# A change to a kernel

A Trainium2 kernel in raw Bass. Each change is traced through the code before it is run; then its result is given, and at the end why.

## The inputs

From the reference program:

~~~python
kernel_name = 'mk_seq_preln_d1_jaxref_r8_8a84ef'
~~~

The reference program's inputs, by name, type and shape:

~~~text
L0_attn_x: float32 [8, 512, 128]
L0_attn_W_qkv: float32 [384, 128]
L0_attn_b_qkv: float32 [384]
L0_attn_W_proj: float32 [128, 128]
L0_attn_b_proj: float32 [128]
L0_ffn_Wg: float32 [128, 8]
L0_ffn_alpha: float32 [8]
L0_ffn_ln_w: float32 [8, 128]
L0_ffn_ln_b: float32 [8, 128]
L0_ffn_fc1_w: float32 [8, 128, 512]
L0_ffn_fc1_b: float32 [8, 512]
L0_ffn_fc2_w: float32 [8, 512, 128]
L0_ffn_fc2_b: float32 [8, 128]
~~~

## The kernel

This version passes the check below. Parts that the changes do not touch are left out, as marked.

~~~python
import math
from contextlib import ExitStack
import numpy as np
import concourse.bass as bass
from concourse import mybir
F32, BF16, U32, I32 = mybir.dt.float32, mybir.dt.bfloat16, mybir.dt.uint32, mybir.dt.int32
ALU = mybir.AluOpType
ACT = mybir.ActivationFunctionType
AX = mybir.AxisListType
P = 128
EPS = 1e-5
NEG = -3.0e38
PARTS = 3
PART_STEP = (0, 2, 3)
STACKED = ((0, 0, 0, 1, 1, 2), (0, 1, 2, 0, 1, 0))
PRODUCTS = len(STACKED[0])
MAX_ROW = P - PARTS
K1, K2 = MAX_ROW, MAX_ROW + PARTS
HPG = 4
BANKFUL = ((4, 1), (3, 1), (2, 2), (1, 4))
UNIT = tuple((blocks, tuple(range(h, h + n))) for blocks, n in BANKFUL for h in range(0, HPG, n))
UNITS = len(UNIT)
ROW_END = tuple(max(u for u in range(UNITS) if UNIT[u][0] == blocks) for blocks in (4, 3, 2, 1))
PV_ORDER = tuple(sorted(range(len(ROW_END)), key=lambda row: ROW_END[row]))
LAG = 24
PV_LAG = 7
FRONT = {"ln_stats": 1, "ln_agg": 3, "xnT": 8, "q": 10, "k": 13, "v": 30}
APPLY = (6, 6, 6, 6)
SPLIT = ((11, 12, 13, 15), (14, 15, 16, 18))
SECOND_HALF = 23
GROUP = {"max_parts": 11, "maxT": 17}
BACK = {"residual": 25, "o_load": 42, "o_invert": 50, "o_spread": 57, "o_scale": 61,
        "proj": 64}
ROUTE = (("acc_store", 99), ("r_stats1", 100), ("r_agg1", 103), ("r_xf", 107), ("r_stats2", 108), ("xfT", 109),
         ("r_agg2", 112), ("gate", 114), ("r_z", 116), ("r_top", 118), ("r_exp", 119), ("r_copy", 119),
         ("r_comb", 122), ("rank", 124))
DISPATCH = 127
SLOTS = 6
P_RING = 12
CAP = 4096
REGION = CAP + 512
TILE = 512
ROW = 132
ID, GATE = 128, 129
EARLY, EARLY_BATCHES = 5, 6
TILES = 23
Z_RING, W_RING = 4, 3
AUX = 8
def build(nc, x, wqT, wkT, wvT, bq, bk, bv, wpT, bp, wg, alpha, wpack, out):
    B, T, C = x.shape
    E = wg.shape[1]
    F = 4 * C
    D = 8
    H = C // D
    NT = T // P
    NG = H // HPG
    G = B * NG
    NK = F // P
    SCALE = float(D) ** -0.5
    extra = {}
    def at(n, *stage):
        extra.setdefault(n, []).append(stage)
# ... lines 63 to 67 left out
            at(n + APPLY[tile], "ln_apply", b, tile)
# ... lines 69 to 103 left out
    MISC = ("xnT", "q", "k", "v", "maxT", "proj", "xfT", "gate", "rank")
    schedule, unread = [], []
    def read_misc():
        while unread:
            schedule.append(("read", unread.pop()))
    def add(*stages):
        for s in stages:
            if s[0] in MISC:
                read_misc()
                unread.append(s)
            schedule.append(s)
# ... lines 115 to 121 left out
    END = G * UNITS + LAG
# ... lines 123 to 129 left out
        if 0 <= pg < G and pu in ROW_END:
            add(("pv", pg, ROW_END.index(pu)))
        add(*extra.pop(n, []))
    rest = sorted(extra.items())
    late = [s for n, stages in rest for s in stages]
    LATE = {6: {"r_top": 0, "r_exp": 0, "r_copy": 0, "r_comb": 1, "rank": 2, "dispatch": 3},
            7: {"o_load": 2, "o_invert": 4, "o_spread": 5, "o_scale": 7, "proj": 8, "acc_store": 9, "r_stats1": 9,
                "r_agg1": 9, "r_xf": 9, "r_stats2": 9, "xfT": 10, "r_agg2": 9, "gate": 11, "r_z": 11, "r_top": 12,
                "r_exp": 12, "r_copy": 12, "r_comb": 12, "rank": 13, "dispatch": 14}}
    LATE_TABLE = 14
    placed = {}
    for s in late:
        place = LATE_TABLE if s[0] in ("table", "pad_rows") else LATE[s[1]][s[0]]
        placed.setdefault(place, []).append(s)
    add(("load", 0), ("load", 1), ("turn_z", 0))
    for i in range(TILES + 1):
        for place in range(3):
            read_misc()
            if place == 0 and i < TILES:
                add(("fc1", i))
                if i + 2 < TILES and i + 2 != EARLY and i + 2 != EARLY + 1:
                    add(("load", i + 2))
            if place == 1:
                if i + 1 < TILES and i + 1 != EARLY:
                    add(("turn_z", i + 1))
# ... lines 155 to 158 left out
            add(*placed.pop(3 * i + place, []))
        if i == EARLY - 1:
            read_misc()
            add(("load", EARLY), ("load", EARLY + 1), ("turn_z", EARLY))
    read_misc()
    assert not placed
    misc_no = {}
    for s in schedule:
        if s[0] in MISC:
            misc_no[s] = len(misc_no)
# ... lines 169 to 174 left out
    with ExitStack() as ctx:
        def sb(name, shape, dt=F32, life=ctx):
            return life.enter_context(nc.sbuf_tensor(name, shape, dt))
        def sem(name):
            return ctx.enter_context(nc.semaphore(name))
        slots = ctx.enter_context(nc.psum_tensor("slots", [P, SLOTS, 512], F32))
        acc_bank = ctx.enter_context(nc.psum_tensor("acc_bank", [P, 512], F32))
        misc = ctx.enter_context(nc.psum_tensor("misc", [P, 512], F32))
        ident = sb("ident", [P, P])
# ... lines 184 to 188 left out
        expert_ids = sb("expert_ids", [P, 2 * NT, E])
        tri_b = sb("tri_b", [P, P], BF16)
        ones_b = sb("ones_b", [P, P], BF16)
        token_ids = sb("token_ids", [P, B * NT], I32)
        steps_i = sb("steps_i", [P, E], I32)
        multiples = sb("multiples", [P, E])
        tiles_i = sb("tiles_i", [P, TILES], I32)
        tiles_f = sb("tiles_f", [P, TILES])
        upto = sb("upto", [P, E, E])
        region = sb("region", [P, E])
        blank = sb("blank", [P, TILE // P, ROW])
# ... lines 200 to 206 left out
        xt = sb("xt", [P, B * NT, C])
# ... lines 208 to 213 left out
        xfT = sb("xfT", [P, T])
# ... lines 215 to 226 left out
        base = sb("base", [P, E])
# ... lines 228 to 230 left out
        pos = sb("pos", [P, 2, 2 * NT], U32)
        ends = sb("ends", [P, E], I32)
        counts = sb("counts", [P, E])
        over = sb("over", [P, E, E])
        whole = sb("whole", [P, E])
        through = sb("through", [P, E])
        ahead = sb("ahead", [P, E])
# ... lines 238 to 244 left out
        o_dram = nc.dram_tensor("o_dram", [B, NG, P, T], F32, kind="Internal").ap()
        inv_dram = nc.dram_tensor("inv_dram", [B, H, T], F32, kind="Internal").ap()
        z_dram = nc.dram_tensor("z_dram", [E * REGION + TILE, ROW], F32, kind="Internal").ap()
        acc_dram = nc.dram_tensor("acc_dram", [B * T + TILE, C], F32, kind="Internal").ap()
        with ExitStack() as attention:
            def sb_a(name, shape, dt=F32):
                return sb(name, shape, dt, attention)
# ... lines 252 to 266 left out
            o_inv = sb_a("o_inv", [P, T])
        z_in = sb("z_in", [P, Z_RING, TILE // P, ROW])
        w_in = sb("w_in", [P, W_RING, F + NK * C + AUX])
        hdnT = sb("hdnT", [P, 2, TILE])
        hidden = sb("hidden", [P, 2, NK, TILE])
        yT = sb("yT", [P, 2, TILE])
        y = sb("y", [P, 2, TILE // P, C])
        s_x = [sem(f"s_x{b}") for b in range(B)]
        s_wqkv, s_wp, s_small = (sem(n) for n in ("s_wqkv", "s_wp", "s_small"))
        s_pool = sem("s_pool")
# ... lines 277 to 287 left out
        s_free = sem("s_free")
# ... lines 289 to 303 left out
        s_sel, s_pos, s_copy, s_table = sem("s_sel"), sem("s_pos"), sem("s_copy"), sem("s_table")
        s_blank, s_rows, s_ends = sem("s_blank"), sem("s_rows"), sem("s_ends")
        s_disp = [sem(f"s_disp{j}") for j in range(2)]
        s_acc = [sem(f"s_acc{j}") for j in range(2)]
        s_zin = [sem(f"s_zin{j}") for j in range(Z_RING)]
        s_win = [sem(f"s_win{j}") for j in range(W_RING)]
        s_tz, s_hdn, s_h, s_gelu = sem("s_tz"), sem("s_hdn"), sem("s_h"), sem("s_gelu")
        s_y, s_yT, s_ty, s_ys = sem("s_y"), sem("s_yT"), sem("s_ty"), sem("s_ys")
        s_add = sem("s_add")
        s_out = sem("s_out")
        def wait(eng, semaphore, value):
            if value > 0:
                eng.wait_ge(semaphore, value)
        def unit_of(n):
            g, u = divmod(n, UNITS)
            blocks, heads = UNIT[u]
            return g, u, blocks * P, heads
        def columns(n, slot):
            _, _, w, heads = unit_of(n)
            return slots[:, slot, 0:len(heads) * w].rearrange("p (h w) -> p h w", w=w)
        def probs_of(n):
            _, _, w, heads = unit_of(n)
            return probs[:, n % P_RING, 0:len(heads) * w].rearrange("p (h w) -> p h w", w=w)
        def wait_slot(eng, stage):
            i = slot_no[stage]
            if i >= SLOTS:
                kind, n = fills[i - SLOTS]
                wait(eng, s_max if kind == "pass1" else s_exp, n + 1)
            return i % SLOTS
        def wait_filled(eng, stage):
            wait(eng, s_fill, misc_no[stage] + 1)
        def list_of(i):
            return int(i >= EARLY)
        def weights(i):
            return w_in[:, i % W_RING, :]
        def aux(i, column):
            first = F + NK * C + column
            return w_in[:, i % W_RING, first:first + 1]
        block = ctx.enter_context(nc.Block())
        def walk(handlers, fills_misc=False):
            for s in schedule:
                if s[0] == "read" and not fills_misc:
                    s = s[1]
                elif s[0] in MISC and not fills_misc:
                    continue
                if s[0] in handlers:
                    handlers[s[0]](*s[1:])
        @block.sync
        def _(sp):
            def load_x(b):
                sp.dma_start(xt[:, NT * b:NT * b + NT, :],
                             x[b].rearrange("(n p) c -> p n c", p=P)).then_inc(s_x[b], 16)
# ... lines 356 to 384 left out
            def store_max(g):
                b, hg = divmod(g, NG)
                wait(sp, s_free, misc_no[("maxT", g)] + 1)
                sp.dma_start(stack[0][b % 2][MAX_ROW:K2, HPG * hg:HPG * hg + HPG, :], max_rows[:, g % 2, :])\
                  .then_inc(s_mrow[g % 2], 16)
            def store_o(g):
                b, hg = divmod(g, NG)
                wait(sp, s_pvout, g + 1)
                sp.dma_start(o_dram[b, hg], oT[:, g % 2, :]).then_inc(s_ostore[g % 2], 16)
# ... lines 394 to 402 left out
            def store_inverse(b):
                wait(sp, s_inv, b + 1)
                sp.dma_start(inv_dram[b].rearrange("h (a t) -> (h a) t", t=H * T // P), sums[:, :])\
                  .then_inc(s_invst, 16)
            def spread_inverse(b):
                sp.wait_ge(s_invst, 16 * (b + 1))
                wait(sp, s_on, b)
                sp.dma_start(o_inv[:, :], inv_dram[b].rearrange("h (a t) -> h a t", a=1).broadcast_to([H, D, T]))\
                  .then_inc(s_invload, 16)
            def init_rows():
                sp.wait_ge(s_blank, 1)
                sp.dma_start(z_dram[E * REGION:E * REGION + TILE, :].rearrange("(p n) w -> p n w", p=P), blank[:, :, :])\
                  .then_inc(s_rows, 16)
                sp.dma_start(acc_dram[B * T:B * T + TILE, :].rearrange("(p n) c -> p n c", p=P),
                             blank[:, :, 0:C]).then_inc(s_acc[0], 16)
            def pad_rows():
                sp.wait_ge(s_ends, 1)
                for e in range(E):
                    end = sp.value_load(ends[0:1, e:e + 1], min_val=REGION * e, max_val=REGION * e + CAP)
                    sp.dma_start(z_dram[bass.ds(end, TILE), :].rearrange("(p n) w -> p n w", p=P), blank[:, :, :])\
                      .then_inc(s_rows, 16)
            def store_acc(b):
                wait(sp, s_free, misc_no[("proj", b)] + 1)
                sp.dma_start(acc_dram[T * b:T * b + T, :].rearrange("(n p) c -> p n c", p=P),
                             xt[:, NT * b:NT * b + NT, :]).then_inc(s_acc[int(b >= EARLY_BATCHES)], 16)
            def load_tile(i):
                late = list_of(i)
                sp.wait_ge(s_table, late + 1)
                for j in range(2):
                    sp.wait_ge(s_disp[j], 16 * 2 * NT * (B if late else EARLY_BATCHES) // 2)
                if late:
                    sp.wait_ge(s_rows, 16 * (E + 1))
                row = sp.value_load(table[0:1, 0, i:i + 1], min_val=0, max_val=E * REGION)
                expert = sp.value_load(table[0:1, 1, i:i + 1], min_val=0, max_val=E - 1)
                wait(sp, s_add, 64 * (i + 1 - Z_RING))
                sp.dma_start(z_in[:, i % Z_RING, :, :],
                             z_dram[bass.ds(row, TILE), :].rearrange("(p n) w -> p n w", p=P))\
                  .then_inc(s_zin[i % Z_RING], 16)
                wait(sp, s_y, i + 1 - W_RING)
                wait(sp, s_yT, i + 1 - W_RING)
                sp.dma_start(weights(i), wpack[bass.ds(expert, 1), :, :].rearrange("a p w -> (a p) w"))\
                  .then_inc(s_win[i % W_RING], 16)
            walk({"stack": stack_up, "init_ones": init_ones, "load_x": load_x, "maxT": store_max, "o_store": store_o,
                  "o_load": load_o, "o_invert": store_inverse, "o_spread": spread_inverse, "init_rows": init_rows, "pad_rows": pad_rows,
                  "acc_store": store_acc, "load": load_tile})
            sp.wait_ge(s_add, 64 * TILES)
            sp.dma_start(out.rearrange("b (p n) c -> (b p) (n c)", p=16),
                         acc_dram[0:B * T, :].rearrange("(p n) c -> p (n c)", p=16 * B)).then_inc(s_out, 16)
            sp.wait_ge(s_out, 16)
        @block.tensor
        def _(pe):
            def claim(stage):
                wait(pe, s_free, misc_no[stage])
            def transpose_tiles(stage, src):
                for n in range(NT):
                    mm = pe.transpose(misc[:, n * P:n * P + P], src[:, n, :], ident[:, :])
                mm.then_inc(s_fill, 1)
# ... lines 460 to 465 left out
            def project(b, i, name):
                claim((name, b))
                pe.wait_ge(s_wqkv, 16 * 6)
                pe.matmul(misc[:, :], wqkv_s[:, i, :], xnT[:, :], start=True, stop=True).then_inc(s_fill, 1)
# ... lines 470 to 534 left out
            def turn_xf(b):
                claim(("xfT", b))
                wait(pe, s_xf, b + 1)
                transpose_tiles(("xfT", b), xf)
# ... lines 539 to 557 left out
            def turn_z(i):
                if i == 0:
                    wait(pe, s_exp, G * UNITS)
                pe.wait_ge(s_zin[i % Z_RING], 16 * (i // Z_RING + 1))
                wait(pe, s_hdn, i)
                for n in range(TILE // P):
                    mm = pe.transpose(slots[:, NK, n * P:n * P + P], z_in[:, i % Z_RING, n, 0:C], ident[:, :])
                mm.then_inc(s_tz, 1)
            def fc1(i):
                pe.wait_ge(s_win[i % W_RING], 16 * (i // W_RING + 1))
                wait(pe, s_hdn, i + 1)
                for k in range(NK):
                    wait(pe, s_gelu, NK * (i - 1) + k + 1)
                    pe.matmul(slots[:, k, :], weights(i)[:, k * P:k * P + P], hdnT[:, i % 2, :], start=True, stop=True)\
                      .then_inc(s_h, 1)
            def fc2(i):
                if i == 0:
                    wait(pe, s_pvout, G)
                wait(pe, s_yT, i)
                for k in range(NK):
                    wait(pe, s_gelu, NK * i + k + 1)
                    mm = pe.matmul(acc_bank[:, :], weights(i)[:, F + k * C:F + k * C + C], hidden[:, i % 2, k, :],
                                   start=k == 0, stop=k == NK - 1)
                mm.then_inc(s_y, 1)
            def turn_y(i):
                wait(pe, s_yT, i + 1)
                wait(pe, s_ys, i)
                for n in range(TILE // P):
                    mm = pe.transpose(slots[:, NK + 1, n * P:n * P + P], yT[:, i % 2, n * P:n * P + P], ident[:, :])
                mm.then_inc(s_ty, 1)
            walk({"xnT": turn_xn, "q": lambda b: project(b, 0, "q"), "k": lambda b: project(b, 1, "k"),
                  "v": project_v, "pass1": pass1, "pass2": pass2, "pv": pv, "maxT": turn_max,
# ... lines 590 to 592 left out
        def _(act):
            def copy_misc(stage, dst):
                wait_filled(act, stage)
                act.activation(dst, misc[:, :], ACT.Copy).then_inc(s_free, 1)
            def turn_xn(b):
                copy_misc(("xnT", b), xnT[:, :])
            def biased(b, i, name):
                wait_filled(act, (name, b))
                if b > 0:
                    wait(act, s_split, split_no[("split", b - 1, i, 3)] + 1)
                act.activation(qk32[:, i, :], misc[:, :], ACT.Identity, bias=bqk_s[:, i:i + 1]).then_inc(s_free, 1)
            def split(b, i, step):
                if step == 0 and b > 0:
                    for half in range(2):
                        act.wait_ge(s_stack[i][(b - 1) % 2][half], 16 * PRODUCTS * ((b - 1) // 2 + 1))
                if step == 0:
                    wait(act, s_free, misc_no[(("q", b), ("k", b))[i]] + 1)
                if step % 2 == 0:
                    wait(act, s_split, split_no[("split", b, i, step)])
                    act.activation(parts[:, i, step // 2, :], qk32[:, i, :], ACT.Copy).then_inc(s_split, 1)
            def pass2(n):
                slot = slot_no[("pass2", n)] % SLOTS
                wait(act, s_pass2, n + 1)
                if n >= P_RING:
                    old_g, old_u = divmod(n - P_RING, UNITS)
                    row = NT - UNIT[old_u][0]
                    wait(act, s_pv, NT * old_g + PV_ORDER.index(row) + 1)
                act.activation(probs_of(n), columns(n, slot), ACT.Exp, scale=SCALE).then_inc(s_exp, 1)
            def pv_out(g):
                wait(act, s_pv, NT * (g + 1))
                wait(act, s_ostore[g % 2], 16 * (g // 2))
                act.activation(oT[:, g % 2, :], acc_bank[:, :], ACT.Copy).then_inc(s_pvout, 1)
            def copy_z(b):
                wait(act, s_z, b + 1)
                act.activation(z[:, b % 2, 1, :, 0:C], z[:, b % 2, 0, :, 0:C], ACT.Copy).then_inc(s_copy, 1)
            def turn_z(i):
                wait(act, s_tz, i + 1)
                act.wait_ge(s_win[i % W_RING], 16 * (i // W_RING + 1))
                wait(act, s_h, NK * (i - 1))
                act.activation(hdnT[:, i % 2, :], slots[:, NK, :], ACT.Identity, scale=aux(i, 0), bias=aux(i, 1))\
                   .then_inc(s_hdn, 1)
            def fc1(i):
                wait(act, s_y, i - 1)
                for k in range(NK):
                    wait(act, s_h, NK * i + k + 1)
                    act.activation(hidden[:, i % 2, k, :], slots[:, k, :], ACT.Gelu_apprx_tanh, bias=aux(i, 2 + k))\
                       .then_inc(s_gelu, 1)
            walk({"xnT": turn_xn, "q": lambda b: biased(b, 0, "q"), "k": lambda b: biased(b, 1, "k"),
                  "split": split, "pass2": pass2, "pv_out": pv_out,
                  "xfT": lambda b: copy_misc(("xfT", b), xfT[:, :]),
                  "r_copy": copy_z, "turn_z": turn_z, "fc1": fc1})
        @block.vector
        def _(dve):
            chain = [0]
            def link(ins):
                ins.then_inc(s_ln, 1)
                chain[0] += 1
                dve.wait_ge(s_ln, chain[0])
# ... lines 651 to 670 left out
            def ln_stats(b):
                dve.wait_ge(s_x[b], 16)
                variance(xt[:, NT * b:NT * b + NT, :])
# ... lines 674 to 709 left out
            def invert(b):
                wait(dve, s_sums, 16 * (b + 1))
                dve.reciprocal(sums[:, :], sums[:, :]).then_inc(s_inv, 1)
            def scale_o(b):
                wait(dve, s_oload, 16 * (b + 1))
                wait(dve, s_invload, 16 * (b + 1))
                dve.tensor_tensor(onT[:, :], onT[:, :], o_inv[:, :], ALU.mult).then_inc(s_on, 1)
# ... lines 717 to 722 left out
            def stats1(b):
                wait(dve, s_free, misc_no[("proj", b)] + 1)
                variance(xt[:, NT * b:NT * b + NT, :])
            def make_xf(b):
                if b > 0:
                    wait_filled(dve, ("xfT", b - 1))
                normalise(xf, xt[:, NT * b:NT * b + NT, :]).then_inc(s_xf, 1)
            def stats2(b):
                dve.wait_ge(s_xf, b + 1)
                variance(xf)
            def make_z(b):
                wait(dve, s_disp[b % 2], 16 * 2 * NT * (b // 2))
                normalise(z[:, b % 2, 0, :, 0:C], xf).then_inc(s_z, 1)
            def gate(b):
                wait_filled(dve, ("gate", b))
                dve.tensor_copy(gate_in[:, :, :], misc[:, 0:NT * E].rearrange("p (n e) -> p n e", e=E))\
                   .then_inc(s_free, 1)
# ... lines 740 to 759 left out
            def combine(b):
# ... lines 761 to 768 left out
                                       ALU.mult))
                link(dve.tensor_reduce(alpha_of[:, :, :].rearrange("p j n -> p (j n)"), by_alpha[:, :, :], AX.X, ALU.add))
                for j in range(2):
                    dve.tensor_copy(z[:, b % 2, j, :, ID].bitcast(I32), token_ids[:, NT * b:NT * b + NT])
                    last = dve.tensor_tensor(z[:, b % 2, j, :, GATE], alpha_of[:, j, :], gates[:, :, j], ALU.mult)
                last.then_inc(s_comb, 1)
            def put_places(b):
                wait_filled(dve, ("rank", b))
                if b == 0:
                    link(dve.tensor_copy(base[:, :], region[:, :]))
                link(dve.tensor_tensor(place_of[:, :, :], misc[:, 0:NT * E].rearrange("p (n e) -> p n e", e=E),
                                       base[:, :].rearrange("p (a e) -> p a e", a=1).broadcast_to([P, NT, E]), ALU.add))
                dve.tensor_tensor(base[:, :], misc[:, NT * E:NT * E + E], base[:, :], ALU.add).then_inc(s_free, 1)
                for j in range(2):
                    last = dve.tensor_tensor(by_place[:, j, :, :], pick[:, j, :, :], place_of[:, :, :], ALU.mult)
                link(last)
                link(dve.tensor_reduce(pos_f[:, :], by_place[:, :, :, :].rearrange("p j n e -> p (j n) e"), AX.X, ALU.add))
                dve.tensor_copy(pos[:, b % 2, :], pos_f[:, :]).then_inc(s_pos, 1)
            def make_table(late):
                t0, t1 = (EARLY, TILES) if late else (0, EARLY)
                n = t1 - t0
                def row(a):
                    return a[:, :].rearrange("p (a e) -> p a e", a=1)
                def column(a):
                    return a.rearrange("p (t a) -> p t a", a=1)
                dve.wait_ge(s_free, misc_no[("rank", B - 1 if late else EARLY_BATCHES - 1)] + 1)
                if late:
                    dve.tensor_copy(ends[:, :], base[:, :]).then_inc(s_ends, 1)
                link(dve.tensor_tensor(counts[:, :], base[:, :], region[:, :], ALU.subtract))
                link(dve.tensor_tensor(over[:, :, :], column(counts[:, :]).broadcast_to([P, E, E]),
                                       row(multiples).broadcast_to([P, E, E]), ALU.is_gt if late else ALU.is_ge))
                if not late:
                    link(dve.tensor_reduce(whole[:, :], over[:, :, 1:E], AX.X, ALU.add))
                    link(dve.tensor_scalar(ahead[:, :], counts[:, :], float(CAP), None, ALU.is_ge))
                    link(dve.tensor_tensor(whole[:, :], whole[:, :], ahead[:, :], ALU.add))
                else:
                    link(dve.tensor_reduce(whole[:, :], over[:, :, :], AX.X, ALU.add))
                    link(dve.tensor_tensor(whole[:, :], whole[:, :], used[:, :], ALU.subtract))
                link(dve.tensor_tensor(over[:, :, :], row(whole).broadcast_to([P, E, E]), upto[:, :, :], ALU.mult))
                link(dve.tensor_reduce(through[:, :], over[:, :, :], AX.X, ALU.add))
                link(dve.tensor_tensor(ahead[:, :], through[:, :], whole[:, :], ALU.subtract))
                link(dve.tensor_scalar(start_at[:, :], ahead[:, :], -float(TILE), None, ALU.mult))
                link(dve.tensor_tensor(start_at[:, :], start_at[:, :], region[:, :], ALU.add))
# ... lines 812 to 833 left out
            def fc2(i):
                wait(dve, s_y, i + 1)
                wait(dve, s_ty, i - 1)
                dve.tensor_scalar(yT[:, i % 2, :], acc_bank[:, :], aux(i, 6), None, ALU.add).then_inc(s_yT, 1)
            def turn_y(i):
                wait(dve, s_ty, i + 1)
                wait(dve, s_add, 64 * (i - 1))
                dve.tensor_tensor(y[:, i % 2, :, :], slots[:, NK + 1, :].rearrange("p (n c) -> p n c", c=C),
                                  z_in[:, i % Z_RING, :, GATE:GATE + 1].broadcast_to([P, TILE // P, C]), ALU.mult)\
                   .then_inc(s_ys, 1)
            walk({"ln_stats": ln_stats, "ln_agg": aggregate, "ln_apply": ln_apply, "split": split, "v": put_v,
                  "pass1": pass1, "maxT": turn_max, "o_invert": invert, "o_scale": scale_o, "proj": project_out,
                  "r_stats1": stats1, "r_agg1": aggregate, "r_xf": make_xf, "r_stats2": stats2,
                  "r_agg2": aggregate, "r_z": make_z, "gate": gate, "r_top": top_two,
                  "r_comb": combine, "rank": put_places, "table": make_table, "fc2": fc2, "turn_y": turn_y})
        @block.gpsimd
        def _(pool):
            steps = [0]
            def link(ins):
                ins.then_inc(s_pool, 1)
                steps[0] += 1
                pool.wait_ge(s_pool, steps[0])
# ... lines 856 to 870 left out
            def rsqrt(*_):
                variance_no[0] += 1
                wait(pool, s_var, variance_no[0])
                pool.tensor_tensor(rstd[:, :], var_eps[:, :], minus_half[:, :], ALU.pow).then_inc(s_rstd, 1)
            def second_gate(b):
                wait(pool, s_diff, b + 1)
                pool.tensor_tensor(second[:, :], euler[:, :], diff[:, :], ALU.pow).then_inc(s_second, 1)
            def init_stacks():
                pool.wait_ge(s_xn, 1)
                pool.memset(stack[1][0][0:MAX_ROW, :, :].bitcast(F32), 0.0).then_inc(s_zero[1][0], 1)
            def init_second():
                for i in range(2):
                    pool.memset(stack[i][1][0:MAX_ROW, :, :].bitcast(F32), 0.0).then_inc(s_zero[i][1], 1)
            def init_v(*_):
                link(pool.memset(v1[:, :, :, :, :].rearrange("p i n h d -> p (i n h) d"), 0.0))
                pool.memset(v1[:, :, :, :, D:D + 1].rearrange("p i n h d -> p (i n h) d"), 1.0).then_inc(s_vinit, 1)
                pool.wait_ge(s_vinit, 1)
            def init_experts():
                link(pool.iota(ids_i[:, :], pattern=[[0, 2 * NT], [1, E]], base=0, channel_multiplier=0))
                link(pool.tensor_copy(expert_ids[:, :, :].rearrange("p n e -> p (n e)"), ids_i[:, :]))
                link(pool.iota(token_ids[:, :], pattern=[[P, B * NT]], base=0, channel_multiplier=1))
                link(pool.iota(steps_i[:, :], pattern=[[TILE, E]], base=0, channel_multiplier=0))
                link(pool.tensor_copy(multiples[:, :], steps_i[:, :]))
                link(pool.iota(tiles_i[:, :], pattern=[[1, TILES]], base=0, channel_multiplier=0))
                link(pool.tensor_copy(tiles_f[:, :], tiles_i[:, :]))
                link(pool.iota(steps_i[:, :], pattern=[[REGION, E]], base=0, channel_multiplier=0))
                link(pool.tensor_copy(region[:, :], steps_i[:, :]))
                link(pool.memset(upto[:, :, :], 1.0))
                pool.affine_select(out=upto[:, :, :], in_=upto[:, :, :], compare_op=ALU.is_ge, fill=0.0, base=0,
                                   pattern=[[1, E], [-1, E]], channel_multiplier=0).then_inc(s_ids, 1)
            def init_blank():
                link(pool.memset(blank[:, :, :], 0.0))
                link(pool.memset(z[:, :, :, :, GATE + 1:ROW].rearrange("p b j n w -> p (b j n) w"), 0.0))
                pool.iota(blank[:, :, ID].bitcast(I32), pattern=[[1, TILE // P]], base=B * T,
                          channel_multiplier=TILE // P).then_inc(s_blank, 1)
            def dispatch(b, i):
                j, n = divmod(i, NT)
                wait(pool, s_pos, b + 1)
                wait(pool, s_comb, b + 1)
                wait(pool, s_copy if j else s_z, b + 1)
                pool.indirect_dma_start(out=z_dram[:, :],
                                        out_offset=bass.IndirectOffsetOnAxis(ap=pos[:, b % 2, i:i + 1], axis=0),
                                        in_=z[:, b % 2, j, n, :], in_offset=None).then_inc(s_disp[b % 2], 16)
# ... lines 914 to 944 left out
                                   .broadcast_to([P, NT, C]), ALU.add).then_inc(s_resid, 1)
            def turn_y(i):
                wait(pool, s_ys, i + 1)
                if i in (0, EARLY):
                    pool.wait_ge(s_acc[list_of(i)], 16 * (B - EARLY_BATCHES if list_of(i) else EARLY_BATCHES + 1))
                wait(pool, s_add, 64 * i)
                for n in range(TILE // P):
                    pool.indirect_dma_start(out=acc_dram[:, :],
                                            out_offset=bass.IndirectOffsetOnAxis(
                                                ap=z_in[:, i % Z_RING, n, ID:ID + 1].bitcast(U32), axis=0),
                                            in_=y[:, i % 2, n, :], in_offset=None, compute_op=ALU.add)\
                        .then_inc(s_add, 16)
            walk({"init_stacks": init_stacks, "init_second": init_second, "init_v": init_v, "init_experts": init_experts,
                  "init_blank": init_blank, "dispatch": dispatch, "turn_y": turn_y, "ln_agg": rsqrt, "r_agg1": rsqrt, "r_agg2": rsqrt, "split": split, "max_parts": split_max,
                  "pass2": pass2, "residual": residual, "r_exp": second_gate})
NAMES = ("x", "wqT", "wkT", "wvT", "bq", "bk", "bv", "wpT", "bp", "wg", "alpha", "wpack")
def kernel(L0_attn_x, L0_attn_W_qkv, L0_attn_b_qkv, L0_attn_W_proj, L0_attn_b_proj, L0_ffn_Wg, L0_ffn_alpha,
# ... lines 962 to 967 left out
    C = w_qkv.shape[1]
    E, F = _np.shape(L0_ffn_fc1_b)
# ... lines 970 to 982 left out
    for name, value in zip(NAMES, values):
        a = _np.ascontiguousarray(value)
        arrays[f"in_{name}"] = a
        args.append(nc.dram_tensor(f"in_{name}", a.shape, _mybir.dt.from_np(a.dtype), kind="ExternalInput").ap())
    out = nc.dram_tensor("out", arrays["in_x"].shape, _mybir.dt.float32, kind="ExternalOutput").ap()
# ... lines 988 to 991 left out
~~~

## The check

Each version is built for the chip and then run in the instruction-level simulator with its race detector on. The run must end, and the outputs must be finite and agree with the reference within bounds. A version can fail by a data race, a semaphore race, a deadlock, NaN or inf, wrong values, a read of memory that it has not written, or a refusal by the build. The simulator fills memory that was never written with NaN and refuses most reads of bytes that still belong to an earlier tile.

## Change 1, to the kernel above

~~~diff
--- before.py
+++ after.py
@@ -29,23 +29,24 @@
 SPLIT = ((11, 12, 13, 15), (14, 15, 16, 18))
 SECOND_HALF = 23
 GROUP = {"max_parts": 11, "maxT": 17}
-BACK = {"residual": 25, "o_load": 42, "o_invert": 50, "o_spread": 57, "o_scale": 61,
+BACK = {"residual": 25, "o_load": 43, "o_invert": 50, "o_spread": 57, "o_scale": 61,
         "proj": 64}
-ROUTE = (("acc_store", 99), ("r_stats1", 100), ("r_agg1", 103), ("r_xf", 107), ("r_stats2", 108), ("xfT", 109),
+ROUTE = (("r_stats1", 100), ("r_agg1", 103), ("r_xf", 107), ("r_stats2", 108), ("xfT", 109),
          ("r_agg2", 112), ("gate", 114), ("r_z", 116), ("r_top", 118), ("r_exp", 119), ("r_copy", 119),
          ("r_comb", 122), ("rank", 124))
 DISPATCH = 127
 SLOTS = 6
 P_RING = 12
 CAP = 4096
-REGION = CAP + 512
-TILE = 512
+TILE = 256
+REGION = CAP + TILE
 ROW = 132
 ID, GATE = 128, 129
-EARLY, EARLY_BATCHES = 5, 6
-TILES = 23
-Z_RING, W_RING = 4, 3
+EARLY, EARLY_BATCHES = 17, 6
+TILES = 39
+Z_RING, W_RING, Y_RING = 6, 4, 3
 AUX = 8
+AHEAD = 3
 def build(nc, x, wqT, wkT, wvT, bq, bk, bv, wpT, bp, wg, alpha, wpack, out):
     B, T, C = x.shape
     E = wg.shape[1]
@@ -130,25 +131,26 @@
         if 0 <= pg < G and pu in ROW_END:
             add(("pv", pg, ROW_END.index(pu)))
         add(*extra.pop(n, []))
+    add(*(("load", i) for i in range(AHEAD)))
     rest = sorted(extra.items())
     late = [s for n, stages in rest for s in stages]
-    LATE = {6: {"r_top": 0, "r_exp": 0, "r_copy": 0, "r_comb": 1, "rank": 2, "dispatch": 3},
-            7: {"o_load": 2, "o_invert": 4, "o_spread": 5, "o_scale": 7, "proj": 8, "acc_store": 9, "r_stats1": 9,
-                "r_agg1": 9, "r_xf": 9, "r_stats2": 9, "xfT": 10, "r_agg2": 9, "gate": 11, "r_z": 11, "r_top": 12,
-                "r_exp": 12, "r_copy": 12, "r_comb": 12, "rank": 13, "dispatch": 14}}
-    LATE_TABLE = 14
+    LATE = {6: {"r_top": 0, "r_exp": 0, "r_copy": 0, "r_comb": 1, "rank": 3, "dispatch": 4},
+            7: {"o_load": 0, "o_invert": 3, "o_spread": 5, "o_scale": 9, "proj": 10, "r_stats1": 11,
+                "r_agg1": 11, "r_xf": 13, "r_stats2": 13, "xfT": 14, "r_agg2": 13, "gate": 16, "r_z": 16, "r_top": 17,
+                "r_exp": 18, "r_copy": 18, "r_comb": 19, "rank": 21, "dispatch": 22}}
+    LATE_TABLE = 22
     placed = {}
     for s in late:
         place = LATE_TABLE if s[0] in ("table", "pad_rows") else LATE[s[1]][s[0]]
         placed.setdefault(place, []).append(s)
-    add(("load", 0), ("load", 1), ("turn_z", 0))
+    add(("turn_z", 0))
     for i in range(TILES + 1):
         for place in range(3):
             read_misc()
             if place == 0 and i < TILES:
                 add(("fc1", i))
-                if i + 2 < TILES and i + 2 != EARLY and i + 2 != EARLY + 1:
-                    add(("load", i + 2))
+                if i + AHEAD < TILES and not EARLY <= i + AHEAD < EARLY + AHEAD:
+                    add(("load", i + AHEAD))
             if place == 1:
                 if i + 1 < TILES and i + 1 != EARLY:
                     add(("turn_z", i + 1))
@@ -159,9 +161,10 @@
             add(*placed.pop(3 * i + place, []))
         if i == EARLY - 1:
             read_misc()
-            add(("load", EARLY), ("load", EARLY + 1), ("turn_z", EARLY))
+            add(*(("load", EARLY + m) for m in range(AHEAD)), ("turn_z", EARLY))
     read_misc()
     assert not placed
+    add(*(("y_load", b) for b in range(B)), *(("out", b) for b in range(B)))
     misc_no = {}
     for s in schedule:
         if s[0] in MISC:
@@ -189,9 +192,9 @@
         expert_ids = sb("expert_ids", [P, 2 * NT, E])
         tri_b = sb("tri_b", [P, P], BF16)
         ones_b = sb("ones_b", [P, P], BF16)
-        token_ids = sb("token_ids", [P, B * NT], I32)
-        steps_i = sb("steps_i", [P, E], I32)
-        multiples = sb("multiples", [P, E])
+        token_ids = sb("token_ids", [P, 2, B * NT], I32)
+        steps_i = sb("steps_i", [P, CAP // TILE], I32)
+        multiples = sb("multiples", [P, CAP // TILE])
         tiles_i = sb("tiles_i", [P, TILES], I32)
         tiles_f = sb("tiles_f", [P, TILES])
         upto = sb("upto", [P, E, E])
@@ -231,7 +234,8 @@
         pos = sb("pos", [P, 2, 2 * NT], U32)
         ends = sb("ends", [P, E], I32)
         counts = sb("counts", [P, E])
-        over = sb("over", [P, E, E])
+        over = sb("over", [P, E, CAP // TILE])
+        summed = sb("summed", [P, E, E])
         whole = sb("whole", [P, E])
         through = sb("through", [P, E])
         ahead = sb("ahead", [P, E])
@@ -245,7 +249,7 @@
         o_dram = nc.dram_tensor("o_dram", [B, NG, P, T], F32, kind="Internal").ap()
         inv_dram = nc.dram_tensor("inv_dram", [B, H, T], F32, kind="Internal").ap()
         z_dram = nc.dram_tensor("z_dram", [E * REGION + TILE, ROW], F32, kind="Internal").ap()
-        acc_dram = nc.dram_tensor("acc_dram", [B * T + TILE, C], F32, kind="Internal").ap()
+        y_dram = nc.dram_tensor("y_dram", [2 * B * T + TILE, C], F32, kind="Internal").ap()
         with ExitStack() as attention:
             def sb_a(name, shape, dt=F32):
                 return sb(name, shape, dt, attention)
@@ -267,10 +271,12 @@
             o_inv = sb_a("o_inv", [P, T])
         z_in = sb("z_in", [P, Z_RING, TILE // P, ROW])
         w_in = sb("w_in", [P, W_RING, F + NK * C + AUX])
+        y_in = sb("y_in", [P, B, NT, 2 * C])
+        pair = sb("pair", [P, 2, NT, C])
         hdnT = sb("hdnT", [P, 2, TILE])
         hidden = sb("hidden", [P, 2, NK, TILE])
         yT = sb("yT", [P, 2, TILE])
-        y = sb("y", [P, 2, TILE // P, C])
+        y = sb("y", [P, Y_RING, TILE // P, C])
         s_x = [sem(f"s_x{b}") for b in range(B)]
         s_wqkv, s_wp, s_small = (sem(n) for n in ("s_wqkv", "s_wp", "s_small"))
         s_pool = sem("s_pool")
@@ -304,12 +310,13 @@
         s_sel, s_pos, s_copy, s_table = sem("s_sel"), sem("s_pos"), sem("s_copy"), sem("s_table")
         s_blank, s_rows, s_ends = sem("s_blank"), sem("s_rows"), sem("s_ends")
         s_disp = [sem(f"s_disp{j}") for j in range(2)]
-        s_acc = [sem(f"s_acc{j}") for j in range(2)]
+        s_yin = [sem(f"s_yin{b}") for b in range(B)]
+        s_sum = sem("s_sum")
         s_zin = [sem(f"s_zin{j}") for j in range(Z_RING)]
         s_win = [sem(f"s_win{j}") for j in range(W_RING)]
         s_tz, s_hdn, s_h, s_gelu = sem("s_tz"), sem("s_hdn"), sem("s_h"), sem("s_gelu")
         s_y, s_yT, s_ty, s_ys = sem("s_y"), sem("s_yT"), sem("s_ty"), sem("s_ys")
-        s_add = sem("s_add")
+        s_add = [sem(f"s_add{j}") for j in range(Y_RING)]
         s_out = sem("s_out")
         def wait(eng, semaphore, value):
             if value > 0:
@@ -330,12 +337,16 @@
                 kind, n = fills[i - SLOTS]
                 wait(eng, s_max if kind == "pass1" else s_exp, n + 1)
             return i % SLOTS
+        def wait_added(eng, i):
+            eng.wait_ge(s_add[i % Y_RING], 32 * (i // Y_RING + 1))
         def wait_filled(eng, stage):
             wait(eng, s_fill, misc_no[stage] + 1)
         def list_of(i):
             return int(i >= EARLY)
         def weights(i):
             return w_in[:, i % W_RING, :]
+        def half(bank, i):
+            return bank[:, TILE * (i % 2):TILE * (i % 2) + TILE]
         def aux(i, column):
             first = F + NK * C + column
             return w_in[:, i % W_RING, first:first + 1]
@@ -413,18 +424,21 @@
                 sp.wait_ge(s_blank, 1)
                 sp.dma_start(z_dram[E * REGION:E * REGION + TILE, :].rearrange("(p n) w -> p n w", p=P), blank[:, :, :])\
                   .then_inc(s_rows, 16)
-                sp.dma_start(acc_dram[B * T:B * T + TILE, :].rearrange("(p n) c -> p n c", p=P),
-                             blank[:, :, 0:C]).then_inc(s_acc[0], 16)
             def pad_rows():
                 sp.wait_ge(s_ends, 1)
                 for e in range(E):
                     end = sp.value_load(ends[0:1, e:e + 1], min_val=REGION * e, max_val=REGION * e + CAP)
                     sp.dma_start(z_dram[bass.ds(end, TILE), :].rearrange("(p n) w -> p n w", p=P), blank[:, :, :])\
                       .then_inc(s_rows, 16)
-            def store_acc(b):
-                wait(sp, s_free, misc_no[("proj", b)] + 1)
-                sp.dma_start(acc_dram[T * b:T * b + T, :].rearrange("(n p) c -> p n c", p=P),
-                             xt[:, NT * b:NT * b + NT, :]).then_inc(s_acc[int(b >= EARLY_BATCHES)], 16)
+            def load_y(b):
+                for i in range(TILES - Y_RING, TILES):
+                    wait_added(sp, i)
+                sp.dma_start(y_in[:, b, :, :], y_dram[2 * T * b:2 * T * b + 2 * T, :]
+                             .rearrange("(n p j) c -> p n (j c)", p=P, j=2)).then_inc(s_yin[b], 16)
+            def store_out(b):
+                wait(sp, s_sum, b + 1)
+                sp.dma_start(out[b].rearrange("(n p) c -> p n c", p=P), xt[:, NT * b:NT * b + NT, :])\
+                  .then_inc(s_out, 16)
             def load_tile(i):
                 late = list_of(i)
                 sp.wait_ge(s_table, late + 1)
@@ -434,7 +448,8 @@
                     sp.wait_ge(s_rows, 16 * (E + 1))
                 row = sp.value_load(table[0:1, 0, i:i + 1], min_val=0, max_val=E * REGION)
                 expert = sp.value_load(table[0:1, 1, i:i + 1], min_val=0, max_val=E - 1)
-                wait(sp, s_add, 64 * (i + 1 - Z_RING))
+                if i >= Z_RING:
+                    wait_added(sp, i - Z_RING)
                 sp.dma_start(z_in[:, i % Z_RING, :, :],
                              z_dram[bass.ds(row, TILE), :].rearrange("(p n) w -> p n w", p=P))\
                   .then_inc(s_zin[i % Z_RING], 16)
@@ -444,11 +459,8 @@
                   .then_inc(s_win[i % W_RING], 16)
             walk({"stack": stack_up, "init_ones": init_ones, "load_x": load_x, "maxT": store_max, "o_store": store_o,
                   "o_load": load_o, "o_invert": store_inverse, "o_spread": spread_inverse, "init_rows": init_rows, "pad_rows": pad_rows,
-                  "acc_store": store_acc, "load": load_tile})
-            sp.wait_ge(s_add, 64 * TILES)
-            sp.dma_start(out.rearrange("b (p n) c -> (b p) (n c)", p=16),
-                         acc_dram[0:B * T, :].rearrange("(p n) c -> p (n c)", p=16 * B)).then_inc(s_out, 16)
-            sp.wait_ge(s_out, 16)
+                  "load": load_tile, "y_load": load_y, "out": store_out})
+            sp.wait_ge(s_out, 16 * B)
         @block.tensor
         def _(pe):
             def claim(stage):
@@ -559,31 +571,31 @@
                 if i == 0:
                     wait(pe, s_exp, G * UNITS)
                 pe.wait_ge(s_zin[i % Z_RING], 16 * (i // Z_RING + 1))
-                wait(pe, s_hdn, i)
+                wait(pe, s_hdn, i - 1)
                 for n in range(TILE // P):
-                    mm = pe.transpose(slots[:, NK, n * P:n * P + P], z_in[:, i % Z_RING, n, 0:C], ident[:, :])
+                    mm = pe.transpose(half(slots[:, NK, :], i)[:, n * P:n * P + P], z_in[:, i % Z_RING, n, 0:C], ident[:, :])
                 mm.then_inc(s_tz, 1)
             def fc1(i):
                 pe.wait_ge(s_win[i % W_RING], 16 * (i // W_RING + 1))
                 wait(pe, s_hdn, i + 1)
                 for k in range(NK):
-                    wait(pe, s_gelu, NK * (i - 1) + k + 1)
-                    pe.matmul(slots[:, k, :], weights(i)[:, k * P:k * P + P], hdnT[:, i % 2, :], start=True, stop=True)\
+                    wait(pe, s_gelu, NK * (i - 2) + k + 1)
+                    pe.matmul(half(slots[:, k, :], i), weights(i)[:, k * P:k * P + P], hdnT[:, i % 2, :], start=True, stop=True)\
                       .then_inc(s_h, 1)
             def fc2(i):
                 if i == 0:
                     wait(pe, s_pvout, G)
-                wait(pe, s_yT, i)
+                wait(pe, s_yT, i - 1)
                 for k in range(NK):
                     wait(pe, s_gelu, NK * i + k + 1)
-                    mm = pe.matmul(acc_bank[:, :], weights(i)[:, F + k * C:F + k * C + C], hidden[:, i % 2, k, :],
+                    mm = pe.matmul(half(acc_bank[:, :], i), weights(i)[:, F + k * C:F + k * C + C], hidden[:, i % 2, k, :],
                                    start=k == 0, stop=k == NK - 1)
                 mm.then_inc(s_y, 1)
             def turn_y(i):
                 wait(pe, s_yT, i + 1)
-                wait(pe, s_ys, i)
+                wait(pe, s_ys, i - 1)
                 for n in range(TILE // P):
-                    mm = pe.transpose(slots[:, NK + 1, n * P:n * P + P], yT[:, i % 2, n * P:n * P + P], ident[:, :])
+                    mm = pe.transpose(half(slots[:, NK + 1, :], i)[:, n * P:n * P + P], yT[:, i % 2, n * P:n * P + P], ident[:, :])
                 mm.then_inc(s_ty, 1)
             walk({"xnT": turn_xn, "q": lambda b: project(b, 0, "q"), "k": lambda b: project(b, 1, "k"),
                   "v": project_v, "pass1": pass1, "pass2": pass2, "pv": pv, "maxT": turn_max,
@@ -629,13 +641,13 @@
                 wait(act, s_tz, i + 1)
                 act.wait_ge(s_win[i % W_RING], 16 * (i // W_RING + 1))
                 wait(act, s_h, NK * (i - 1))
-                act.activation(hdnT[:, i % 2, :], slots[:, NK, :], ACT.Identity, scale=aux(i, 0), bias=aux(i, 1))\
+                act.activation(hdnT[:, i % 2, :], half(slots[:, NK, :], i), ACT.Identity, scale=aux(i, 0), bias=aux(i, 1))\
                    .then_inc(s_hdn, 1)
             def fc1(i):
                 wait(act, s_y, i - 1)
                 for k in range(NK):
                     wait(act, s_h, NK * i + k + 1)
-                    act.activation(hidden[:, i % 2, k, :], slots[:, k, :], ACT.Gelu_apprx_tanh, bias=aux(i, 2 + k))\
+                    act.activation(hidden[:, i % 2, k, :], half(slots[:, k, :], i), ACT.Gelu_apprx_tanh, bias=aux(i, 2 + k))\
                        .then_inc(s_gelu, 1)
             walk({"xnT": turn_xn, "q": lambda b: biased(b, 0, "q"), "k": lambda b: biased(b, 1, "k"),
                   "split": split, "pass2": pass2, "pv_out": pv_out,
@@ -769,7 +781,7 @@
                                        ALU.mult))
                 link(dve.tensor_reduce(alpha_of[:, :, :].rearrange("p j n -> p (j n)"), by_alpha[:, :, :], AX.X, ALU.add))
                 for j in range(2):
-                    dve.tensor_copy(z[:, b % 2, j, :, ID].bitcast(I32), token_ids[:, NT * b:NT * b + NT])
+                    dve.tensor_copy(z[:, b % 2, j, :, ID].bitcast(I32), token_ids[:, j, NT * b:NT * b + NT])
                     last = dve.tensor_tensor(z[:, b % 2, j, :, GATE], alpha_of[:, j, :], gates[:, :, j], ALU.mult)
                 last.then_inc(s_comb, 1)
             def put_places(b):
@@ -795,17 +807,17 @@
                 if late:
                     dve.tensor_copy(ends[:, :], base[:, :]).then_inc(s_ends, 1)
                 link(dve.tensor_tensor(counts[:, :], base[:, :], region[:, :], ALU.subtract))
-                link(dve.tensor_tensor(over[:, :, :], column(counts[:, :]).broadcast_to([P, E, E]),
-                                       row(multiples).broadcast_to([P, E, E]), ALU.is_gt if late else ALU.is_ge))
+                link(dve.tensor_tensor(over[:, :, :], column(counts[:, :]).broadcast_to([P, E, CAP // TILE]),
+                                       row(multiples).broadcast_to([P, E, CAP // TILE]), ALU.is_gt if late else ALU.is_ge))
                 if not late:
-                    link(dve.tensor_reduce(whole[:, :], over[:, :, 1:E], AX.X, ALU.add))
+                    link(dve.tensor_reduce(whole[:, :], over[:, :, 1:CAP // TILE], AX.X, ALU.add))
                     link(dve.tensor_scalar(ahead[:, :], counts[:, :], float(CAP), None, ALU.is_ge))
                     link(dve.tensor_tensor(whole[:, :], whole[:, :], ahead[:, :], ALU.add))
                 else:
                     link(dve.tensor_reduce(whole[:, :], over[:, :, :], AX.X, ALU.add))
                     link(dve.tensor_tensor(whole[:, :], whole[:, :], used[:, :], ALU.subtract))
-                link(dve.tensor_tensor(over[:, :, :], row(whole).broadcast_to([P, E, E]), upto[:, :, :], ALU.mult))
-                link(dve.tensor_reduce(through[:, :], over[:, :, :], AX.X, ALU.add))
+                link(dve.tensor_tensor(summed[:, :, :], row(whole).broadcast_to([P, E, E]), upto[:, :, :], ALU.mult))
+                link(dve.tensor_reduce(through[:, :], summed[:, :, :], AX.X, ALU.add))
                 link(dve.tensor_tensor(ahead[:, :], through[:, :], whole[:, :], ALU.subtract))
                 link(dve.tensor_scalar(start_at[:, :], ahead[:, :], -float(TILE), None, ALU.mult))
                 link(dve.tensor_tensor(start_at[:, :], start_at[:, :], region[:, :], ALU.add))
@@ -834,14 +846,20 @@
             def fc2(i):
                 wait(dve, s_y, i + 1)
                 wait(dve, s_ty, i - 1)
-                dve.tensor_scalar(yT[:, i % 2, :], acc_bank[:, :], aux(i, 6), None, ALU.add).then_inc(s_yT, 1)
+                dve.tensor_scalar(yT[:, i % 2, :], half(acc_bank[:, :], i), aux(i, 6), None, ALU.add).then_inc(s_yT, 1)
             def turn_y(i):
                 wait(dve, s_ty, i + 1)
-                wait(dve, s_add, 64 * (i - 1))
-                dve.tensor_tensor(y[:, i % 2, :, :], slots[:, NK + 1, :].rearrange("p (n c) -> p n c", c=C),
+                if i >= Y_RING:
+                    wait_added(dve, i - Y_RING)
+                dve.tensor_tensor(y[:, i % Y_RING, :, :], half(slots[:, NK + 1, :], i).rearrange("p (n c) -> p n c", c=C),
                                   z_in[:, i % Z_RING, :, GATE:GATE + 1].broadcast_to([P, TILE // P, C]), ALU.mult)\
                    .then_inc(s_ys, 1)
-            walk({"ln_stats": ln_stats, "ln_agg": aggregate, "ln_apply": ln_apply, "split": split, "v": put_v,
+            def sum_y(b):
+                dve.wait_ge(s_yin[b], 16)
+                link(dve.tensor_tensor(pair[:, b % 2, :, :], y_in[:, b, :, 0:C], y_in[:, b, :, C:2 * C], ALU.add))
+                tile = xt[:, NT * b:NT * b + NT, :]
+                dve.tensor_tensor(tile, pair[:, b % 2, :, :], tile, ALU.add).then_inc(s_sum, 1)
+            walk({"y_load": sum_y, "ln_stats": ln_stats, "ln_agg": aggregate, "ln_apply": ln_apply, "split": split, "v": put_v,
                   "pass1": pass1, "maxT": turn_max, "o_invert": invert, "o_scale": scale_o, "proj": project_out,
                   "r_stats1": stats1, "r_agg1": aggregate, "r_xf": make_xf, "r_stats2": stats2,
                   "r_agg2": aggregate, "r_z": make_z, "gate": gate, "r_top": top_two,
@@ -888,20 +906,20 @@
             def init_experts():
                 link(pool.iota(ids_i[:, :], pattern=[[0, 2 * NT], [1, E]], base=0, channel_multiplier=0))
                 link(pool.tensor_copy(expert_ids[:, :, :].rearrange("p n e -> p (n e)"), ids_i[:, :]))
-                link(pool.iota(token_ids[:, :], pattern=[[P, B * NT]], base=0, channel_multiplier=1))
-                link(pool.iota(steps_i[:, :], pattern=[[TILE, E]], base=0, channel_multiplier=0))
+                link(pool.iota(token_ids[:, :, :], pattern=[[1, 2], [2 * P, B * NT]], base=0, channel_multiplier=2))
+                link(pool.iota(steps_i[:, :], pattern=[[TILE, CAP // TILE]], base=0, channel_multiplier=0))
                 link(pool.tensor_copy(multiples[:, :], steps_i[:, :]))
                 link(pool.iota(tiles_i[:, :], pattern=[[1, TILES]], base=0, channel_multiplier=0))
                 link(pool.tensor_copy(tiles_f[:, :], tiles_i[:, :]))
-                link(pool.iota(steps_i[:, :], pattern=[[REGION, E]], base=0, channel_multiplier=0))
-                link(pool.tensor_copy(region[:, :], steps_i[:, :]))
+                link(pool.iota(steps_i[:, 0:E], pattern=[[REGION, E]], base=0, channel_multiplier=0))
+                link(pool.tensor_copy(region[:, :], steps_i[:, 0:E]))
                 link(pool.memset(upto[:, :, :], 1.0))
                 pool.affine_select(out=upto[:, :, :], in_=upto[:, :, :], compare_op=ALU.is_ge, fill=0.0, base=0,
                                    pattern=[[1, E], [-1, E]], channel_multiplier=0).then_inc(s_ids, 1)
             def init_blank():
                 link(pool.memset(blank[:, :, :], 0.0))
                 link(pool.memset(z[:, :, :, :, GATE + 1:ROW].rearrange("p b j n w -> p (b j n) w"), 0.0))
-                pool.iota(blank[:, :, ID].bitcast(I32), pattern=[[1, TILE // P]], base=B * T,
+                pool.iota(blank[:, :, ID].bitcast(I32), pattern=[[1, TILE // P]], base=2 * B * T,
                           channel_multiplier=TILE // P).then_inc(s_blank, 1)
             def dispatch(b, i):
                 j, n = divmod(i, NT)
@@ -945,15 +963,12 @@
                                    .broadcast_to([P, NT, C]), ALU.add).then_inc(s_resid, 1)
             def turn_y(i):
                 wait(pool, s_ys, i + 1)
-                if i in (0, EARLY):
-                    pool.wait_ge(s_acc[list_of(i)], 16 * (B - EARLY_BATCHES if list_of(i) else EARLY_BATCHES + 1))
-                wait(pool, s_add, 64 * i)
                 for n in range(TILE // P):
-                    pool.indirect_dma_start(out=acc_dram[:, :],
+                    pool.indirect_dma_start(out=y_dram[:, :],
                                             out_offset=bass.IndirectOffsetOnAxis(
                                                 ap=z_in[:, i % Z_RING, n, ID:ID + 1].bitcast(U32), axis=0),
-                                            in_=y[:, i % 2, n, :], in_offset=None, compute_op=ALU.add)\
-                        .then_inc(s_add, 16)
+                                            in_=y[:, i % Y_RING, n, :], in_offset=None, bounds_check=2 * B * T - 1, oob_is_err=False)\
+                        .then_inc(s_add[i % Y_RING], 16)
             walk({"init_stacks": init_stacks, "init_second": init_second, "init_v": init_v, "init_experts": init_experts,
                   "init_blank": init_blank, "dispatch": dispatch, "turn_y": turn_y, "ln_agg": rsqrt, "r_agg1": rsqrt, "r_agg2": rsqrt, "split": split, "max_parts": split_max,
                   "pass2": pass2, "residual": residual, "r_exp": second_gate})
~~~

### Trace

1. Hunks in order.
- Constants: `TILE` 512→256, `REGION` 4352, `EARLY` 17, `TILES` 39, rings 6/4/3, `AHEAD` 3; `acc_store` dropped, `o_load` 42→43.
- Schedule: three early loads, new `LATE` places, `y_load`/`out` at the end.
- Tiles: `token_ids` [P,2,B*NT], `steps_i`/`multiples`/`over` 16 wide, `summed`, `y_dram`, `y_in`, `pair`, `y` ring 3.
- Semaphores: `s_acc` gone; `s_yin[b]`, `s_sum`, `s_add[3]` new.
- Helpers `wait_added` and `half`.
- SP: `load_y`, `store_out`; final copy removed.
- PE/ACT/DVE: half banks; PE waits loosened by one tile.
- DVE: table widths, `sum_y`.
- Pool: doubled ids, plain scatter with a bounds check, `s_acc` and `s_add` waits removed.

2. Sizes. APPLY has four tiles, so NT=4 and T=512. `LATE` names batches 6 and 7 as the last, so B=8. The old 23 tiles equal 8192/512 + 7, so E=8; the new count is 8192/256 + 7 = 39. Six batches give 6144 = 24·256 assignments. The eight remainders sum to a multiple of 256 no larger than 8·255, hence at most 7·256, so at least 17 full tiles exist. `EARLY = 17` agrees.

3. Table. Early: `over[:, :, 1:CAP // TILE]` counts multiples 256..3840, and `is_ge CAP` adds the sixteenth: a floor. Late: `is_gt` over 0..3840 gives a ceiling. `upto` is 8×8, and the product now goes to `summed`, written before `through` is reduced. The rest of `make_table` is left out. Regions: a pad starts at most at REGION·e+4096 and takes 256 rows, exactly filling 4352. The blank tile at E·REGION fits the tensor's final 256 rows.

4. Ids. `pattern=[[1, 2], [2 * P, B * NT]]`, multiplier 2, gives j + 256·col + 2p = 2·token + j. `load_y` maps n·256 + p·2 + j to [p, n, (j c)]: the same row. Blank ids start at 8192, above `2 * B * T - 1`, and are dropped with `oob_is_err=False`. Is every row 0..8191 written? Each token is dispatched once for j=0 and once for j=1, and the tiles cover all rows. Each index is unique, so removing the accumulating add and its `s_acc` initialisation leaves no read of unwritten `y_dram`.

5. Scatter semaphores. Tile i adds 2·16 to `s_add[i % 3]`. Tile 3 shares a semaphore with tile 0; its scatter needs `s_ys` 4, and DVE `turn_y(3)` first runs `wait_added(0)`: 32. So the two tiles are never in flight together there, which meets the Trainium skill's DMA rule that only the full count shows landing. Tile 38 is on semaphore 2 with target 32·13=416. `load_y` waits for 36, 37, 38, one per semaphore, each 416, so all 39 tiles have landed. The removed `wait(pool, s_add, 64 * i)` only serialised adds; the writes now go to disjoint rows.

6. Rings. `load(6)` reuses `z_in` slot 0 after `wait_added(0)`, which follows the gate read, the id read and the transposes. `load(4)` reuses `w_in` slot 0 after `s_y` ≥ 1 and `s_yT` ≥ 1; gelu bias reads precede fc2(0). `y` slot i%3 is freed by `wait_added(i-3)`. Loads 17, 18, 19 are skipped at i=14..16 and added after i=16; load 20 comes at i=17, so none is missing or doubled.

7. Does PE write half of a bank while ACT reads the other half? The Trainium skill's PSUM page says a collision is by bank and quadrant, even at disjoint columns. For fc1(i) the gelu wait is loosened to `NK * (i - 2) + k + 1`. But `wait(pe, s_hdn, i + 1)` needs ACT `turn_z(i)`, which the schedule puts after ACT `fc1(i-1)`; ACT is a strict FIFO. At i=1: `s_hdn` 2 comes after the four gelus of tile 0. At i=17, `turn_z(17)` is added after fc1(16). Bank k is therefore idle.

8. Bank 4: `turn_z(i)` waits `s_hdn` i−1, yet PE's preceding `fc1(i-1)` waited `s_hdn` ≥ i, which is the read of the other half. At i=17 fc1(16) again precedes. No overlap.

9. `acc_bank` and bank 5. The lines placing fc2 and `turn_y` are left out. The loop has TILES+1 trips, and the last has neither fc1 nor `turn_z`, which suits fc2(i−1) followed by turn_y(i−1) in trip i. With that order PE turn_y(i−1) waited `s_yT` ≥ i before fc2(i), so DVE has read the other half; and turn_y(i) waits `s_yT` ≥ i+1, which on DVE's FIFO lies after turn_y(i−1). If instead fc2(i) came before turn_y(i−1), PE could meet DVE in `acc_bank`. That order is not shown, so this stays open as a risk.

10. Half-bank accumulation. fc2's `start` clears bits for the whole bank, but the other half's group is already stopped and data is not cleared. Each fc2 group runs its four matmuls consecutively, so no open group is disturbed.

11. Late places. Batch 7: `o_load` 0, `o_invert` 3, `o_spread` 5, `o_scale` 9, `proj` 10, through `dispatch` 22, all increasing with dependency; `r_agg2` at 13 is listed after `r_stats2` of the same place. Place 22 is i=7, well before the late loads at i=16. Could SP block on a load whose consumer needs a later SP stage? load(4) at i=1 waits fc2(0), which needs no batch-7 data; `o_spread` follows at place 5. load(6) at i=3 waits fc2(2); `proj` at place 10 needs only the spread already issued. No cycle.

12. Space. `z_in`..`y` grows from 49504 to 75072 bytes (6336+16512+32768+4096+2048+8192+2048+3072) in the memory freed by `attention`. Could `hidden` at 61760 fall on something batch 7 still needs? `o_inv` is that scope's last allocation; four stacks, if there, already take 65536 bytes, and `probs` of 12·512 elements adds at least 12288, putting `o_inv` past 75072. The other lines are left out. `y_in` is written only after every scatter.

13. `sum_y`. `s_yin[b]` is waited, `pair` is linked through `s_ln` before the second add, and `xt` was last written for `proj`, whose `s_free` DVE waited in `stats1`; all its later readers shown come earlier. `store_out` waits `s_sum` b+1, and the end waits 16·B=128. Operands are SBUF, with one PSUM input at most in DVE `turn_y`.

14. `value_load` rises from 54 to 86 on SP; the Trainium skill does not say how many registers are held. Nothing printed shows a refusal.

15. Weighing: the riskiest new access is PE writing half of a bank behind the loosened waits. It closes for fc1 and `turn_z` by `wait(pe, s_hdn, i + 1)`, and for the fc2/`turn_y` pair by `wait(pe, s_yT, i + 1)` under the likely order. No certain fault was found; the forecast is a pass, with a PSUM bank conflict as the main alternative.

Verdict before the run: it passes the check (chance of passing: 77 in 100).

### Result

The version passed the check. It also gave the right result on a Trainium2 chip.

## Why change 1 passed

A near version failed with a data race:

~~~text
RaceCondition: Single-core race (core 0)
WRITE(y_dram) without proper synchronization with prior op WRITE(y_dram) that updates s_add0 to 208, but this WRITE only waited on s_add0 >= 192. Both are SDMA packets (numbered per (queue, engine) ring, over the whole run, in the order their producers registered them): prior is packet #100 on SWDGE queue 0 (qPoolDynamic) engine 3; current is packet #104 on SWDGE queue 0 (qPoolDynamic) engine 1: different SDMA engines of one queue, and nothing but a waited semaphore orders packets across engines. Remedy: wait the earlier DMA's semaphore before issuing the later one, or keep every packet of one [cut]
[cut]
~~~

From that version to this one:

~~~diff
--- before.py
+++ after.py
@@ -968,5 +968,5 @@
                                             out_offset=bass.IndirectOffsetOnAxis(
                                                 ap=z_in[:, i % Z_RING, n, ID:ID + 1].bitcast(U32), axis=0),
-                                            in_=y[:, i % Y_RING, n, :], in_offset=None)\
+                                            in_=y[:, i % Y_RING, n, :], in_offset=None, bounds_check=2 * B * T - 1, oob_is_err=False)\
                         .then_inc(s_add[i % Y_RING], 16)
             walk({"init_stacks": init_stacks, "init_second": init_second, "init_v": init_v, "init_experts": init_experts,
~~~

The riskiest place is the Pool scatter into `y_dram`. The change drops `wait(pool, s_add, 64 * i)`, so the scatters of neighbouring tiles, and no longer only those of one tile, may be in flight together. That is sound only if no two of them write the same row.

Real rows are distinct: `token_ids` holds 2·token + j, and each pair is dispatched once. Pad rows are not: `init_blank` numbers them from `2 * B * T` with `base=2 * B * T` and a multiplier of `TILE // P`, so every pad block carries the same 256 ids, 8192 to 8447, and several tiles end in pads. `bounds_check=2 * B * T - 1, oob_is_err=False` drops those rows, so nothing is written for them.

The near version lacks only those two arguments. Its message names two WRITEs of `y_dram`, the prior one raising `s_add0` to 208 = 32·6 + 16, the current one having waited only for 192 = 32·6. The prior is thus the first scatter of tile 18, the seventh on that semaphore; the current one is a later scatter, of tile 20 at the latest, since DVE's `turn_y(21)` waits for 224 on that semaphore. The two versions differ only in dropping ids above 8191, so the two scatters met on pad rows. The deciding rule, that only a waited semaphore orders packets on different engines, is in the message, and the Trainium skill's DMA page agrees. In the kernel before the change, `wait(pool, s_add, 64 * i)` kept different tiles' adds apart.

The trace in hindsight. The forecast was right. Step 4 decided it: blank ids are dropped by the bounds check. It did not add that the pad ids repeat from tile to tile, and step 15 named the half banks as the riskiest place instead.
Too broad: step 4's "Each index is unique" is true of real rows only, since pad ids repeat from tile to tile. Step 5's "the writes now go to disjoint rows" is true, but only because the bounds check drops the pad ids, which step 5 does not say.
Step 9 rested on a guessed order of fc2 and `turn_y`. Step 12 rested on left-out allocations and step 14 on unknown register use; the pass closes both doubts.

To carry over. When an accumulate or a wait that serialised indirect scatters is removed, check padding indices as well as real ones for repeats between scatters in flight, and find the line that drops or orders them.
